# A change to a kernel

A Trainium2 kernel in raw Bass. Each change is traced through the code before it is run; then its result is given, and at the end why.

## The inputs

From the reference program:

~~~python
kernel_name = 'mk_sandwich_d1_jaxref_r8_29bc3e'
~~~

The reference program's inputs, by name, type and shape:

~~~text
L0_attn_hidden_states: float32 [2, 1024, 512]
L0_attn_w_in: float32 [1284, 512]
L0_attn_conv_w: float32 [768, 4]
L0_attn_conv_b: float32 [768]
L0_attn_A_log: float32 [4]
L0_attn_D: float32 [4]
L0_attn_dt_bias: float32 [4]
L0_attn_w_out: float32 [512, 512]
L0_attn_ln1_w: float32 [512]
L0_attn_ln2_w: float32 [512]
L0_attn_gate_w: float32 [1792, 512]
L0_attn_up_w: float32 [1792, 512]
L0_attn_down_w: float32 [512, 1792]
L0_ffn_lora_A: float32 [8, 16, 512]
L0_ffn_lora_B: float32 [8, 512, 16]
L0_ffn_W: float32 [512, 512]
L0_ffn_bias: float32 [512]
L0_ffn_lora_weights: float32 [8]
~~~

## The kernel

This version passes the check below. Parts that the changes do not touch are left out, as marked.

~~~python
from contextlib import ExitStack
import concourse.bass as bass
from concourse import mybir
F32 = mybir.dt.float32
F32R = mybir.dt.float32r
ALU = mybir.AluOpType
ACT = mybir.ActivationFunctionType
P = 128
EPS = 1e-5
BATCH, SEQ, D_MODEL = 2, 1024, 512
HEADS, STATE, TAPS = 4, 128, 4
D_INNER = 512
# ... lines 13 to 17 left out
TILES = 4
BT = TILES * P
BLOCKS = BATCH * SEQ // BT
CPB = TILES // BATCH
CW = CPB * P
FT = INTER // P
ORDER = [b * CPB + c for c in range(CPB) for b in range(BATCH)]
CONV = 2 + HEADS
# ... lines 26 to 30 left out
IN_AT = [[9, 10], [0, 1, 2], [3, 4, 5], [6, 7, 8]]
CONV_AT = [[], [1], [2, 3, 4], [5, 6]]
# ... lines 33 to 35 left out
        self.sem = ctx.enter_context(nc.semaphore(name))
        self.per = per
        self.base = SEED if seeded else 0
    def at(self, block, n=None):
        return (block + self.base) * self.per + (self.per if n is None else n)
# ... lines 41 to 50 left out
def state_space_phase(nc, x, w_in, w_out, conv_w, conv_b, a_log, d_skip, dt_bias, ln1, h_scratch):
    with ExitStack() as ctx:
        def sb(name, shape, dt=F32):
            return ctx.enter_context(nc.sbuf_tensor(name, shape, dt))
# ... lines 55 to 64 left out
        raw = sb("raw", [P, CONV, BATCH, TAPS - 1 + CW])
        CX = CONV * BT
        cx = sb("cx", [P, 2 * CX])
# ... lines 68 to 85 left out
        s_hi, s_lo = sb("s_hi", [P, 2, HEADS, P], F32R), sb("s_lo", [P, 2, HEADS, P], F32R)
        y32 = sb("y32", [P, HEADS, P])
        y_hi, y_lo = sb("y_hi", [P, HEADS, P], F32R), sb("y_lo", [P, HEADS, P], F32R)
        ident, upper = sb("ident", [P, P]), sb("upper", [P, P])
        after_f, ones_f = xb32[:, 0, :], xb32[:, 1, :]
        after, ones = sb("after", [P, P], F32R), sb("ones", [P, P], F32R)
        ln1_sb, cw_sb, cb_sb = sb("ln1_sb", [P, KD]), sb("cw_sb", [P, CONV, TAPS]), sb("cb_sb", [P, CONV])
        head_sb = sb("head_sb", [P, 3, HEADS])
        neg_a = sb("neg_a", [P, HEADS])
# ... lines 95 to 101 stand in the diff
        dtraw = sb("dtraw", [P, TILES, 2 * HEADS])
        dtt = sb("dtt", [P, 8, DH])
        dtv, a_hi, a_lo = sb("dtv", [P, DH]), sb("a_hi", [P, DH], F32R), sb("a_lo", [P, DH])
        wd = sb("wd", [P, HEADS])
        p_in = [psum("p_in0"), psum("p_in1")]
        p_tr, p_d, p_s, p_y, p_st, p_o = (psum(n) for n in ("p_tr", "p_d", "p_s", "p_y", "p_st", "p_o"))
        ln1_in, par_in, wout_in = (sig(n, 1, False) for n in ("ln1_in", "par_in", "wout_in"))
        win_in = [sig(f"win_in{k}", 1, False) for k in range(KD)]
        x_in = sig("x_in", 32, False)
# ... lines 111 to 117 left out
        dve = {n: sig(n, per) for n, per in dict(
            bn_made=TILES, mean_var=TILES, normed=TILES, zt_lo_made=TILES, tap=4 * CONV, hist=1,
            dt_abs=1, dt_step=14, dt_tail=4, dt_ready=1, xb_copied=4, xb_lo_made=4, wd_made=4, xs_made=4,
            t1=4, t2=4, att_made=4, s_lo_made=4, s_updated=4, y_gated=4, y_lo_made=4, xhat=4, h_made=4).items()}
        act = {n: sig(n, per) for n, per in dict(
            zt_hi_made=TILES, in_out=NG, silu_made=CONV, dt_exp=1, dec_made=4, ecs_made=4, c_hi_made=4, b_hi_made=4,
            xb_hi_made=4, att_hi_made=4, cp_hi_made=4, xs_hi_made=4, s_hi_made=4, y_hi_made=4).items()}
        pool = {n: sig(n, per) for n, per in dict(
            ln_step=11, ln_scale=1, r_made=4, mdt_made=4, c_lo_made=4, b_lo_made=4, att_lo_made=4, cp_made=4,
# ... lines 127 to 132 left out
        def cxs(i, first, count):
            return cx[:, bass.ds((i % 2) * CX + first, count)]
# ... lines 135 to 147 left out
        def _(sp):
# ... lines 149 to 168 left out
            sp.dma_start(cw_sb[:], conv_w).then_inc(par_in.sem, 16)
            sp.dma_start(cb_sb[:], conv_b).then_inc(par_in.sem, 16)
            for n, src in enumerate((a_log, d_skip, dt_bias)):
                sp.dma_start(head_sb[:, n, :], src).then_inc(par_in.sem, 16)
# ... lines 173 to 176 left out
            def body(i, first, more):
                if more:
                    sp.wait_ge(s["zt_ps"].sem, s["zt_ps"].at(i))
                    load_x(i + 1)
                if not first:
                    for q in range(1, TILES):
                        store_and_load(i - 1, q)
                if more:
# ... lines 185 to 195 left out
        def _(t):
            for v in pe.values():
                v.seed(t)
            def turn(j):
                for u in range(TILES):
                    t.wait_ge(s["normed"].sem, s["normed"].at(j, u + 1))
                    if u == 0:
                        t.wait_ge(s["in_out"].sem, s["in_out"].at(j - 1))
                    if u >= 2:
                        t.wait_ge(s["zt_lo_made"].sem, s["zt_lo_made"].at(j, u - 1))
                    for k in range(KD):
                        ins = nc.tensor.transpose(p_in[u % 2][:, k * P:(k + 1) * P], xin[:, u, k * P:(k + 1) * P], ident[:, :])
                    ins.then_inc(s["zt_ps"].sem, 1)
            def project(j, groups):
                for g in groups:
# ... lines 211 to 232 left out
            def front(i, q):
# ... lines 234 to 242 left out
                t.wait_ge(s["c_hi_made"].sem, s["c_hi_made"].at(i, q + 1))
# ... lines 244 to 246 left out
                t.wait_ge(s["t2"].sem, s["t2"].at(i, q))
# ... lines 248 to 253 left out
            def back(i, q):
# ... lines 255 to 274 left out
                ins.then_inc(s["y_ps"].sem, 1)
            def output(i, q):
                t.wait_ge(wo_lo_made.sem, wo_lo_made.at(0, 1))
                t.wait_ge(s["y_hi_made"].sem, s["y_hi_made"].at(i, q + 1))
                t.wait_ge(s["y_lo_made"].sem, s["y_lo_made"].at(i, q + 1))
                t.wait_ge(s["h_made"].sem, s["h_made"].at(i, q))
                n = 0
                for h in range(HEADS):
                    for l, r in split_passes(y_hi, y_lo, wo_hi, wo_lo):
# ... lines 284 to 306 stand in the diff
            t.wait_ge(wi_lo_pool.sem, wi_lo_pool.at(0, 2))
            project(0, IN_AT[1] + IN_AT[2] + IN_AT[3])
            body(0, True, True)
# ... lines 310 to 316 stand in the diff
        def _(a):
            for v in act.values():
                v.seed(a)
            def turn(j):
                for u in range(TILES):
                    a.wait_ge(s["zt_ps"].sem, s["zt_ps"].at(j, u + 1))
                    if u == 0:
                        a.wait_ge(s["in_ps"].sem, s["in_ps"].at(j - 1))
                    nc.scalar.copy(zt_hi[:, :, u * P:(u + 1) * P],
                                   p_in[u % 2][:, :].rearrange("p (k t) -> p k t", k=KD)).then_inc(s["zt_hi_made"].sem, 1)
            def evacuate(j, groups):
                for g in groups:
                    kind, _, n = IN_GROUPS[g]
                    a.wait_ge(s["in_ps"].sem, s["in_ps"].at(j, g + 1))
                    if kind == "dt":
                        a.wait_ge(s["dt_abs"].sem, s["dt_abs"].at(j - 1))
                        ins = nc.scalar.copy(dtraw[:, :, :].rearrange("p u e -> p (u e)"), p_in[g % 2][:, 0:TILES * 2 * HEADS])
                    elif kind == "conv":
                        a.wait_ge(s["hist"].sem, s["hist"].at(j - 1))
                        ins = nc.scalar.copy(raw[:, n, :, TAPS - 1:], p_in[g % 2][:, :].rearrange("p (b t) -> p b t", b=BATCH))
                    else:
                        ins = nc.scalar.activation(zs[:, bass.ds((j % 2) * ZS + n * BT, BT)], p_in[g % 2][:, :], ACT.Silu)
                    ins.then_inc(s["in_out"].sem, 1)
            def dt_exp(j):
                a.wait_ge(s["dt_abs"].sem, s["dt_abs"].at(j))
                nc.scalar.activation(dtt[:, 2, :], dtt[:, 1, :], ACT.Exp, scale=-1.0).then_inc(s["dt_exp"].sem, 1)
            def silu(j, first, count):
# ... lines 344 to 354 stand in the diff
                a.wait_ge(s["s_updated"].sem, s["s_updated"].at(i, q - 1))
                nc.scalar.copy(flat(s_hi[:, q % 2, :, :]), flat(state[:, b, :, :])).then_inc(s["s_hi_made"].sem, 1)
                a.wait_ge(s["d_ps"].sem, s["d_ps"].at(i, q + 1))
                a.wait_ge(s["t1"].sem, s["t1"].at(i, q))
                nc.scalar.activation(flat(dec[:, :, :]), p_d[:, :], ACT.Exp).then_inc(s["dec_made"].sem, 1)
                a.wait_ge(s["tr_ps"].sem, s["tr_ps"].at(i, q + 1))
                nc.scalar.copy(xb_hi[:, q % 2, :, :].rearrange("p n t -> p (n t)"), p_tr[:, 0:2 * P]).then_inc(s["xb_hi_made"].sem, 1)
                a.wait_ge(s["cs_ps"].sem, s["cs_ps"].at(i, q + 1))
                a.wait_ge(s["s_decayed"].sem, s["s_decayed"].at(i, q))
                nc.scalar.activation(flat(ecs[:, :, :]), p_d[:, :], ACT.Exp).then_inc(s["ecs_made"].sem, 1)
            def halves(i, q):
                a.wait_ge(s["xs_made"].sem, s["xs_made"].at(i, q + 1))
                a.wait_ge(s["st_ps"].sem, s["st_ps"].at(i, q))
                nc.scalar.copy(flat(xs_hi[:, :, :]), flat(xs32[:, :, :])).then_inc(s["xs_hi_made"].sem, 1)
                a.wait_ge(s["cp_made"].sem, s["cp_made"].at(i, q + 1))
                nc.scalar.copy(flat(cp_hi[:, q % 2, :, :]), flat(cp32[:, :, :])).then_inc(s["cp_hi_made"].sem, 1)
                a.wait_ge(s["att_made"].sem, s["att_made"].at(i, q + 1))
                nc.scalar.copy(flat(att_hi[:, q % 2, :, :]), flat(att32[:, :, :])).then_inc(s["att_hi_made"].sem, 1)
            def back(i, q):
# ... lines 374 to 406 stand in the diff
                back(i, 1)
                prepare(i, 3)
                if more:
                    evacuate(i + 1, IN_AT[2][1:])
            wv = cx[:, 0:KD * D_PROJ].rearrange("p (k n) -> p k n", k=KD)
            def split_w(k):
                a.wait_ge(win_scaled.sem, win_scaled.at(0, k + 1))
                nc.scalar.copy(wi_hi[:, k, :], wv[:, k, 0:NW])
                nc.scalar.copy(wdt[:, k, 0:HEADS], wv[:, k, NW:D_PROJ]).then_inc(wi_hi_made.sem, 1)
            for k in range(KD):
                split_w(k)
            turn(0)
            a.wait_ge(par_in.sem, par_in.at(0, 5 * 16))
            nc.scalar.activation(neg_a[:, :], head_sb[:, 0, :], ACT.Exp).then_inc(neg_a_made.sem, 1)
            evacuate(0, IN_AT[1][:1])
            dt_exp(0)
            evacuate(0, IN_AT[1][1:])
            evacuate(0, IN_AT[2])
# ... lines 425 to 433 stand in the diff
            body(BLOCKS - 1, False, False)
            last = BLOCKS - 1
            front(last, 3)
            halves(last, 3)
            back(last, 2)
            back(last, 3)
        @block.gpsimd
        def _(g):
# ... lines 442 to 447 left out
            nc.gpsimd.memset(mhalf[:, :], -0.5).then_inc(consts.sem, 1)
# ... lines 449 to 452 left out
                                    pattern=[[1, P]], channel_multiplier=-1).then_inc(consts.sem, 1)
            nc.gpsimd.affine_select(out=after_f, in_=after_f, compare_op=ALU.is_gt, fill=0.0, base=0,
                                    pattern=[[-1, P]], channel_multiplier=1).then_inc(mask_made.sem, 1)
            g.wait_ge(mask_made.sem, mask_made.at(0, 5))
            nc.gpsimd.tensor_copy(after[:, :], after_f).then_inc(consts.sem, 1)
            nc.gpsimd.tensor_copy(ones[:, :], ones_f).then_inc(consts.sem, 1)
            def norm_scales(j):
                g.wait_ge(s["mean_var"].sem, s["mean_var"].at(j))
# ... lines 461 to 486 stand in the diff
                if q == 0:
                    g.wait_ge(s["dt_ready"].sem, s["dt_ready"].at(i))
                g.wait_ge(s["cs_ps"].sem, s["cs_ps"].at(i, q))
                nc.gpsimd.tensor_tensor(r_hi[:, :, :], over_heads(upper[:, :]), per_head(a_hi[:, hs].bitcast(F32)), ALU.mult)
                nc.gpsimd.tensor_tensor(r_lo[:, :, :], over_heads(upper[:, :]), per_head(a_lo[:, hs]), ALU.mult)\
                    .then_inc(s["r_made"].sem, 1)
                g.wait_ge(s["t1"].sem, s["t1"].at(i, q))
                nc.gpsimd.tensor_tensor(mdt[:, :, :], over_heads(upper[:, :]), per_head(dtv[:, hs]), ALU.mult)\
# ... lines 495 to 498 left out
                g.wait_ge(s["c_hi_made"].sem, s["c_hi_made"].at(i, q + 1))
# ... lines 500 to 502 left out
            def front(i, q):
# ... lines 504 to 513 left out
                                        flat(cp_hi[:, q % 2, :, :].bitcast(F32)), ALU.subtract).then_inc(s["cp_lo_made"].sem, 1)
                g.wait_ge(s["att_hi_made"].sem, s["att_hi_made"].at(i, q + 1))
                nc.gpsimd.tensor_tensor(flat(att_lo[:, q % 2, :, :]), flat(att32[:, :, :]),
                                        flat(att_hi[:, q % 2, :, :].bitcast(F32)), ALU.subtract).then_inc(s["att_lo_made"].sem, 1)
                g.wait_ge(s["s_lo_made"].sem, s["s_lo_made"].at(i, q + 1))
                decay = ecs[:, :, P - 1:P].broadcast_to([P, HEADS, P])
                nc.gpsimd.tensor_tensor(state[:, u // CPB, :, :], state[:, u // CPB, :, :], decay, ALU.mult)\
                    .then_inc(s["s_decayed"].sem, 1)
            def body(i, first, more):
# ... lines 523 to 534 stand in the diff
                prepare(i, 3)
            g.wait_ge(consts.sem, consts.at(0, 5))
            norm_scales(0)
            wv = cx[:, 0:KD * D_PROJ].rearrange("p (k n) -> p k n", k=KD)
            for k in range(1, KD, 2):
                g.wait_ge(wi_hi_made.sem, wi_hi_made.at(0, k + 1))
                nc.gpsimd.tensor_tensor(wi_lo[:, k, :], wv[:, k, 0:NW], wi_hi[:, k, :].bitcast(F32), ALU.subtract)\
                    .then_inc(wi_lo_pool.sem, 1)
            g.wait_ge(wo_hi_made.sem, wo_hi_made.at(0, 1))
            nc.gpsimd.tensor_tensor(flat(wo_lo[:, :, :]), zs[:, ZS:ZS + HEADS * D_MODEL], flat(wo_hi[:, :, :].bitcast(F32)),
                                    ALU.subtract).then_inc(wo_lo_made.sem, 1)
            prepare(0, 0)
# ... lines 547 to 550 left out
            front(BLOCKS - 1, 3)
        @block.vector
        def _(v):
            for e in dve.values():
                e.seed(v)
            def stats(j):
                v.wait_ge(x_in.sem, x_in.at(j))
                v.wait_ge(s["ln_scale"].sem, s["ln_scale"].at(j - 1))
                for u in range(TILES):
                    nc.vector.bn_stats(bn[:, u, :], xin[:, u, :]).then_inc(s["bn_made"].sem, 1)
                for u in range(TILES):
                    v.wait_ge(s["bn_made"].sem, s["bn_made"].at(j, u + 1))
                    waits_apart(v, passed_vector)
                    nc.vector.bn_aggr(mv[:, u, :], bn[:, u, :]).then_inc(s["mean_var"].sem, 1)
            def normalise(j):
                v.wait_ge(s["ln_scale"].sem, s["ln_scale"].at(j))
                for u in range(TILES):
                    nc.vector.tensor_scalar(xin[:, u, :], xin[:, u, :], lz[:, 0, u:u + 1], lz[:, 1, u:u + 1],
                                            ALU.mult, ALU.add).then_inc(s["normed"].sem, 1)
            def turn(j):
                for u in range(TILES):
                    v.wait_ge(s["zt_hi_made"].sem, s["zt_hi_made"].at(j, u + 1))
                    cols = slice(u * P, (u + 1) * P)
                    nc.vector.tensor_tensor(zt_lo[:, :, cols], p_in[u % 2][:, :].rearrange("p (k t) -> p k t", k=KD),
                                            zt_hi[:, :, cols].bitcast(F32), ALU.subtract).then_inc(s["zt_lo_made"].sem, 1)
            def convolve(j, groups):
                for g in groups:
                    n = IN_GROUPS[g][2]
                    acc = cxs(j, n * BT, BT).rearrange("p (b t) -> p b t", b=BATCH)
                    v.wait_ge(s["in_out"].sem, s["in_out"].at(j, g + 1))
                    if g == 1:
                        v.wait_ge(s["cp_made"].sem, s["cp_made"].at(j - 2))
                    waits_apart(v, passed_vector)
                    nc.vector.tensor_scalar(acc, raw[:, n, :, 0:CW], cw_sb[:, n, 0:1], cb_sb[:, n:n + 1],
                                            ALU.mult, ALU.add).then_inc(s["tap"].sem, 1)
                    for k in range(1, TAPS):
                        v.wait_ge(s["tap"].sem, s["tap"].at(j, (g - 1) * TAPS + k))
                        waits_apart(v, passed_vector)
                        nc.vector.scalar_tensor_tensor(out=acc, in0=raw[:, n, :, k:k + CW], scalar=cw_sb[:, n, k:k + 1],
                                                       in1=acc, op0=ALU.mult, op1=ALU.add).then_inc(s["tap"].sem, 1)
            def keep_history(j):
                v.wait_ge(s["tap"].sem, s["tap"].at(j))
                nc.vector.tensor_copy(raw[:, :, :, 0:TAPS - 1].rearrange("p n b t -> p (n b) t"),
                                      raw[:, :, :, CW:].rearrange("p n b t -> p (n b) t")).then_inc(s["hist"].sem, 1)
            xd, ax, ed, t3, t4, t5, t6, t7 = (dtt[:, n, :] for n in range(8))
            dt_tail = s["dt_tail"]
            def chain(j, n, ins):
                ins.then_inc(s["dt_step"].sem, 1)
                v.wait_ge(s["dt_step"].sem, s["dt_step"].at(j, n))
            def dt_start(j):
                v.wait_ge(s["in_out"].sem, s["in_out"].at(j, 1))
                x3 = xd.rearrange("p (u h) -> p u h", u=TILES)
                bias = head_sb[:, 2:3, :].broadcast_to([P, TILES, HEADS])
                chain(j, 1, nc.vector.tensor_tensor(x3, dtraw[:, :, 0:HEADS], dtraw[:, :, HEADS:], ALU.add))
                chain(j, 2, nc.vector.tensor_tensor(x3, x3, bias, ALU.add))
                nc.vector.scalar_tensor_tensor(out=ax, in0=xd, scalar=-1.0, in1=xd, op0=ALU.mult, op1=ALU.max)\
                    .then_inc(s["dt_abs"].sem, 1)
            def dt_finish(j):
                v.wait_ge(s["dt_exp"].sem, s["dt_exp"].at(j))
                chain(j, 3, nc.vector.tensor_scalar(t3, ed, 2.0, None, ALU.add))
                chain(j, 4, nc.vector.reciprocal(t4, t3))
                chain(j, 5, nc.vector.tensor_tensor(t5, ed, t4, ALU.mult))
                chain(j, 6, nc.vector.tensor_tensor(t6, t5, t5, ALU.mult))
# ... lines 614 to 616 left out
                for c in reversed(terms[:-1]):
                    v.wait_ge(s["dt_step"].sem, s["dt_step"].at(j, n))
                    nc.vector.scalar_tensor_tensor(out=t7, in0=t7, scalar=c, in1=t6, op0=ALU.add, op1=ALU.mult)\
# ... lines 620 to 622 left out
                nc.vector.scalar_tensor_tensor(out=t7, in0=t7, scalar=1.0, in1=t5, op0=ALU.add, op1=ALU.mult)\
# ... lines 624 to 626 left out
            def dt_write(j):
                v.wait_ge(s["mdt_made"].sem, s["mdt_made"].at(j - 1))
                v.wait_ge(s["wd_made"].sem, s["wd_made"].at(j - 1))
                nc.vector.tensor_scalar(t3, xd, 0.0, None, ALU.max).then_inc(dt_tail.sem, 1)
                v.wait_ge(dt_tail.sem, dt_tail.at(j, 1))
                nc.vector.scalar_tensor_tensor(out=dtv[:, :], in0=t7, scalar=2.0, in1=t3, op0=ALU.mult, op1=ALU.add)\
                    .then_inc(dt_tail.sem, 1)
                v.wait_ge(dt_tail.sem, dt_tail.at(j, 2))
                nc.vector.scalar_tensor_tensor(
                    out=t4.rearrange("p (u h) -> p u h", u=TILES), in0=dtv[:, :].rearrange("p (u h) -> p u h", u=TILES),
                    scalar=-1.0, in1=neg_a[:, :].rearrange("p (o h) -> p o h", o=1).broadcast_to([P, TILES, HEADS]),
                    op0=ALU.mult, op1=ALU.mult).then_inc(dt_tail.sem, 1)
                v.wait_ge(dt_tail.sem, dt_tail.at(j, 3))
                nc.vector.tensor_copy(a_hi[:, :], t4).then_inc(dt_tail.sem, 1)
                v.wait_ge(dt_tail.sem, dt_tail.at(j, 4))
                nc.vector.tensor_tensor(a_lo[:, :], t4, a_hi[:, :].bitcast(F32), ALU.subtract).then_inc(s["dt_ready"].sem, 1)
# ... lines 643 to 649 stand in the diff
                nc.vector.tensor_copy(xb32[:, :, :], cxs(i, 0, 2 * BT).rearrange("p (n t) -> p n t", n=2)[:, :, u * P:(u + 1) * P])\
                    .then_inc(s["xb_copied"].sem, 1)
            def take_state(i, q):
                v.wait_ge(s["s_hi_made"].sem, s["s_hi_made"].at(i, q + 1))
                nc.vector.tensor_tensor(flat(s_lo[:, q % 2, :, :]), flat(state[:, ORDER[q] // CPB, :, :]),
                                        flat(s_hi[:, q % 2, :, :].bitcast(F32)), ALU.subtract).then_inc(s["s_lo_made"].sem, 1)
            def front(i, q):
                u = ORDER[q]
                v.wait_ge(s["xb_hi_made"].sem, s["xb_hi_made"].at(i, q + 1))
# ... lines 659 to 672 left out
                nc.vector.tensor_tensor(flat(att32[:, :, :]), flat(dec[:, :, :]), flat(mdt[:, :, :]), ALU.mult)\
                    .then_inc(s["t1"].sem, 1)
                v.wait_ge(s["t1"].sem, s["t1"].at(i, q + 1))
                v.wait_ge(s["sc_ps"].sem, s["sc_ps"].at(i, q + 1))
                nc.vector.tensor_tensor(flat(att32[:, :, :]), p_s[:, :], flat(att32[:, :, :]), ALU.mult)\
                    .then_inc(s["t2"].sem, 1)
                v.wait_ge(s["t2"].sem, s["t2"].at(i, q + 1))
                for h in range(HEADS):
                    ins = nc.vector.scalar_tensor_tensor(out=att32[:, h, :], in0=ident[:, :], scalar=head_sb[:, 1, h:h + 1],
                                                         in1=att32[:, h, :], op0=ALU.mult, op1=ALU.add)
                ins.then_inc(s["att_made"].sem, 1)
            def back(i, q):
                b = ORDER[q] // CPB
                v.wait_ge(s["st_ps"].sem, s["st_ps"].at(i, q + 1))
                v.wait_ge(s["s_decayed"].sem, s["s_decayed"].at(i, q + 1))
                sv = flat(state[:, b, :, :])
                nc.vector.tensor_tensor(sv, p_st[:, :], sv, ALU.add).then_inc(s["s_updated"].sem, 1)
                v.wait_ge(s["y_ps"].sem, s["y_ps"].at(i, q + 1))
                v.wait_ge(s["y_hi_made"].sem, s["y_hi_made"].at(i, q))
                v.wait_ge(s["y_lo_made"].sem, s["y_lo_made"].at(i, q))
                waits_apart(v, passed_vector)
                j, u = (i, ORDER[q]) if q >= 0 else (i - 1, ORDER[q + TILES])
                nc.vector.tensor_tensor(y32[:, :, :], p_y[:, :].rearrange("p (h t) -> p h t", h=HEADS), z_of(j, u), ALU.mult)\
                    .then_inc(s["y_gated"].sem, 1)
# ... lines 697 to 700 left out
            def output(i, q):
                j, n = (i, q) if q >= 0 else (i - 1, q + TILES)
                u = ORDER[n]
                v.wait_ge(xr_in[u].sem, xr_in[u].at(j))
                waits_apart(v, passed_vector)
                keep = lnk[:, bass.ds(j * 2 * TILES, 2 * TILES)]
                nc.vector.tensor_scalar(xr[:, u, :], xr[:, u, :], keep[:, u:u + 1], keep[:, TILES + u:TILES + u + 1],
                                        ALU.mult, ALU.add).then_inc(s["xhat"].sem, 1)
                v.wait_ge(s["xhat"].sem, s["xhat"].at(i, q + 1))
                v.wait_ge(s["o_ps"].sem, s["o_ps"].at(i, q + 1))
                nc.vector.tensor_tensor(xr[:, u, :], p_o[:, :], xr[:, u, :], ALU.add).then_inc(s["h_made"].sem, 1)
            def rest(i, q, before=2):
                if before:
                    back(i, q - 1)
                if before > 1:
                    output(i, q - 2)
                if before:
                    low_y(i, q - 1)
            def body(i, first, more):
                if not first:
                    take_state(i - 1, 3)
# ... lines 722 to 755 stand in the diff
            stats(0)
            v.wait_ge(ln1_in.sem, ln1_in.at(0, 16))
            wv = cx[:, 0:KD * D_PROJ].rearrange("p (k n) -> p k n", k=KD)
            def scale_w(k):
                v.wait_ge(win_in[k].sem, win_in[k].at(0, 16))
                nc.vector.tensor_scalar(wv[:, k, :], wv[:, k, :], ln1_sb[:, k:k + 1], None, ALU.mult).then_inc(win_scaled.sem, 1)
            def low_w(k):
                v.wait_ge(wi_hi_made.sem, wi_hi_made.at(0, k + 1))
                if k % 2 == 0:
                    nc.vector.tensor_tensor(wi_lo[:, k, :], wv[:, k, 0:NW], wi_hi[:, k, :].bitcast(F32), ALU.subtract)
                nc.vector.tensor_tensor(wdt[:, k, HEADS:], wv[:, k, NW:D_PROJ], wdt[:, k, 0:HEADS].bitcast(F32), ALU.subtract)\
                    .then_inc(wi_lo_made.sem, 1)
            scale_w(0)
            scale_w(1)
            low_w(0)
            scale_w(2)
            scale_w(3)
            normalise(0)
            low_w(1)
# ... lines 775 to 791 stand in the diff
            body(BLOCKS - 1, False, False)
            last = BLOCKS - 1
            take_state(last, 3)
            front(last, 3)
            rest(last, 3)
            back(last, 3)
            output(last, 2)
            low_y(last, 3)
            output(last, 3)
def mlp_phase(nc, x, ln2, gate, up, down, lora_a, lora_b, w_ffn, ffn_bias, lora_coef, h_scratch, out):
    with ExitStack() as ctx:
        def sb(name, shape, dt=F32):
            return ctx.enter_context(nc.sbuf_tensor(name, shape, dt))
# ... lines 805 to 829 left out
        mhalf = sb("mhalf2", [P, TILES])
# ... lines 831 to 836 left out
        par_in, lora_in, wt_in = (sig(n, 1, False) for n in ("par2_in", "lora_in", "wt_in"))
# ... lines 838 to 846 left out
        act = {n: sig(n, per) for n, per in dict(
            silu_made=FT, m_hi_made=FT, gu_hi_made=FT, dn_hi_made=FT, z2_hi_made=TILES, z3_hi_made=TILES).items()}
# ... lines 849 to 861 left out
        def zts(t, j, first, count):
            return t[:, bass.ds((j % 2) * ZT + first, count)]
# ... lines 864 to 871 left out
        def _(sp):
# ... lines 873 to 895 left out
            sp.dma_start(ln2_sb[:, :], ln2).then_inc(par_in.sem, 16)
# ... lines 897 to 907 left out
            def body(j, tail, more):
# ... lines 909 to 911 left out
                if more:
                    load_tile(j + 1, 0)
                for u in range(TILES):
                    if more and u + 1 < TILES:
# ... lines 916 to 929 left out
        def _(t):
# ... lines 931 to 938 left out
            def turn_z3(j, u, more):
                t.wait_ge(s["z3_made"].sem, s["z3_made"].at(j, u + 1))
                t.wait_ge(s["z3_lo_made"].sem, s["z3_lo_made"].at(j, u))
                if more:
# ... lines 943 to 976 left out
            def body(j, tail, more):
                t.wait_ge(s["z2_lo_made"].sem, s["z2_lo_made"].at(j))
                for f in range(FT):
                    t.wait_ge(s["gu_hi_made"].sem, s["gu_hi_made"].at(j, f + 1))
                    t.wait_ge(s["gu_lo_made"].sem, s["gu_lo_made"].at(j, f + 1))
                    t.wait_ge(s["silu_made"].sem, s["silu_made"].at(j, f))
# ... lines 983 to 994 left out
                    if tail and f in Z3_AT:
                        turn_z3(j - 1, Z3_AT[f], more)
                    if tail and f in F_AT:
                        linear(j - 1, F_AT[f])
                    if more and f in F_AT:
# ... lines 1000 to 1014 left out
        def _(a):
# ... lines 1016 to 1036 left out
            def body(j, tail, more):
                for f in range(FT):
                    if f < FT - 1:
                        split_gu(j, f, f + 1)
                    elif more:
# ... lines 1042 to 1045 left out
                    if more and f - 1 in F_AT:
# ... lines 1047 to 1049 left out
                    nc.scalar.activation(g32[:, :], p_g[:, :], ACT.Silu).then_inc(s["silu_made"].sem, 1)
# ... lines 1051 to 1067 left out
        def _(g):
            for v in pool.values():
                v.seed(g)
            nc.gpsimd.memset(mhalf[:, :], -0.5).then_inc(consts.sem, 1)
# ... lines 1072 to 1076 left out
            def chain(step, made, j, n0, row, cols, rms):
                mean, var = mv[:, row, cols, 0], mv[:, row, cols, 1]
                t0, t1, t2, t3 = (tmp[:, row, n, cols] for n in range(4))
                def then(n, ins):
                    ins.then_inc(step.sem, 1)
                    g.wait_ge(step.sem, step.at(j, n0 + n))
                    waits_apart(g, passed_pool)
                if rms:
                    then(1, nc.gpsimd.tensor_tensor(t0, mean, mean, ALU.mult))
                    then(2, nc.gpsimd.tensor_tensor(t1, t0, var, ALU.add))
                    then(3, nc.gpsimd.tensor_scalar(t2, t1, EPS, 1.0, ALU.add, ALU.mult))
                    nc.gpsimd.tensor_tensor(scl[:, row, 0, cols], t2, mhalf[:, cols], ALU.pow).then_inc(made.sem, 1)
                else:
                    then(1, nc.gpsimd.tensor_scalar(t2, var, EPS, 1.0, ALU.add, ALU.mult))
                    then(2, nc.gpsimd.tensor_tensor(scl[:, row, 0, cols], t2, mhalf[:, cols], ALU.pow))
                    then(3, nc.gpsimd.tensor_tensor(t0, mean, scl[:, row, 0, cols], ALU.mult))
                    nc.gpsimd.tensor_scalar(scl[:, row, 1, cols], t0, -1.0, 1.0, ALU.mult, ALU.mult).then_inc(made.sem, 1)
            def split_lo(j, n, f):
                cols = slice(f * P, (f + 1) * P)
                g.wait_ge(s["gu_hi_made"].sem, s["gu_hi_made"].at(j, n))
                for w in range(2):
                    ins = nc.gpsimd.tensor_tensor(gu_lo[:, f % 2, :, w, :], w_gu[:, :, w, cols],
                                                  gu_hi[:, f % 2, :, w, :].bitcast(F32), ALU.subtract)
                ins.then_inc(s["gu_lo_made"].sem, 1)
            def norm_h(j, u):
# ... lines 1102 to 1104 left out
                chain(s["st_h"], s["sc_h"], j, 3 * u, H, slice(u, u + 1), True)
            def end(j, u):
                g.wait_ge(s["n3_made"].sem, s["n3_made"].at(j, u + 1))
                nc.gpsimd.tensor_tensor(fo[:, :], fo[:, :], x1[:, u, :], ALU.add).then_inc(s["out_made"].sem, 1)
            def norm_3(j, u):
                g.wait_ge(s["mv_3"].sem, s["mv_3"].at(j, u + 1))
                waits_apart(g, passed_pool)
                chain(s["st_3"], s["sc_3"], j, 3 * u, N3, slice(u, u + 1), False)
            def norm_1(j):
# ... lines 1114 to 1116 left out
                chain(s["st_1"], s["sc_1"], j, 0, N1, slice(0, TILES), False)
            def first_sum(j):
                g.wait_ge(x1_in.sem, x1_in.at(j))
                for u in range(TILES):
                    g.wait_ge(s["n1_made"].sem, s["n1_made"].at(j, u + 1))
                    nc.gpsimd.tensor_tensor(x1[:, u, :], x1[:, u, :], hr[:, u, :], ALU.add).then_inc(s["x1_made"].sem, 1)
            def norm_2(j):
# ... lines 1124 to 1126 left out
                chain(s["st_2"], s["sc_2"], j, 0, N2, slice(0, TILES), False)
            def body(j, tail, more):
                for f in range(FT):
                    if f < FT - 1:
                        split_lo(j, f + 2, f + 1)
                    elif more:
# ... lines 1133 to 1144 left out
                    if more and f in Z3_AT:
# ... lines 1146 to 1163 left out
        def _(v):
            for e in dve.values():
                e.seed(v)
            def stats(src, row, u, bn_sig, mv_sig, j):
                nc.vector.bn_stats(bn[:, row, u, :], src).then_inc(bn_sig.sem, 1)
                v.wait_ge(bn_sig.sem, bn_sig.at(j, u + 1))
                waits_apart(v, passed_vector)
                nc.vector.bn_aggr(mv[:, row, u, :], bn[:, row, u, :]).then_inc(mv_sig.sem, 1)
            def scaled(dst, src, row, u):
                return nc.vector.tensor_scalar(dst, src, scl[:, row, 0, u:u + 1], scl[:, row, 1, u:u + 1], ALU.mult, ALU.add)
            def scale_weights(c):
                v.wait_ge(piece_in[c].sem, piece_in[c].at(0, 48))
                v.wait_ge(par_in.sem, par_in.at(0, 16))
# ... lines 1177 to 1184 left out
            def norm_h(j, u):
                v.wait_ge(hz_in[u % 2].sem, hz_in[u % 2].at(j, 16 * (u // 2 + 1)))
                v.wait_ge(s["sc_h"].sem, s["sc_h"].at(j - 1, u + 1))
                stats(hz[:, u % 2, :], H, u, s["bn_h"], s["mv_h"], j)
# ... lines 1189 to 1196 left out
            def sums(j):
# ... lines 1198 to 1200 left out
                for u in range(TILES):
                    nc.vector.tensor_tensor(hr[:, u, :], p_m[u][:, :], hr[:, u, :], ALU.add).then_inc(s["h2_made"].sem, 1)
            def first_stats(j):
                for u in range(TILES):
                    v.wait_ge(s["h2_made"].sem, s["h2_made"].at(j, u + 1))
                    stats(hr[:, u, :], N1, u, s["bn_1"], s["mv_1"], j)
# ... lines 1207 to 1210 left out
            def second_stats(j):
                v.wait_ge(s["sc_2"].sem, s["sc_2"].at(j - 1))
                for u in range(TILES):
                    v.wait_ge(s["x1_made"].sem, s["x1_made"].at(j, u + 1))
                    stats(x1[:, u, :], N2, u, s["bn_2"], s["mv_2"], j)
# ... lines 1216 to 1224 left out
            def linear(j, u):
                v.wait_ge(s["f_ps"].sem, s["f_ps"].at(j, u + 1))
                v.wait_ge(out_done.sem, out_done.at(j, 16 * u))
                nc.vector.tensor_tensor(fo[:, :], p_f[:, :], bias[:, :], ALU.add).then_inc(s["f_made"].sem, 1)
                v.wait_ge(s["f_made"].sem, s["f_made"].at(j, u + 1))
                v.wait_ge(s["sc_3"].sem, s["sc_3"].at(j - 1, u + 1))
                stats(fo[:, :], N3, u, s["bn_3"], s["mv_3"], j)
# ... lines 1232 to 1234 left out
            def body(j, tail, more):
                for f in range(FT):
# ... lines 1237 to 1248 left out
                    if more and f - 1 in F_AT:
                        turn_z2(j + 1, F_AT[f - 1])
                    v.wait_ge(s["u_ps"].sem, s["u_ps"].at(j, f + 1))
                    v.wait_ge(s["silu_made"].sem, s["silu_made"].at(j, f + 1))
# ... lines 1253 to 1258 left out
                    if not tail:
                        if f % PIECE == 0 and f // PIECE + 1 < PIECES:
                            scale_weights(f // PIECE + 1)
                        if f in LORA_AT:
# ... lines 1263 to 1265 left out
                            nc.vector.tensor_tensor(x1[:, k, :], p_f[:, :], x1[:, k, :], ALU.add).then_inc(lora_added.sem, 1)
# ... lines 1267 to 1279 left out
                    if more:
# ... lines 1281 to 1311 left out
def kernel(**inputs):
# ... lines 1313 to 1318 left out
    arrays = {
# ... lines 1320 to 1322 left out
        "conv_w": a["conv_w"].reshape(CONV, P, TAPS).transpose(1, 0, 2),
        "conv_b": columns(a["conv_b"], CONV),
# ... lines 1325 to 1341 left out
~~~

## The check

Each version is built for the chip and then run in the instruction-level simulator with its race detector on. The run must end, and the outputs must be finite and agree with the reference within bounds. A version can fail by a data race, a semaphore race, a deadlock, NaN or inf, wrong values, a read of memory that it has not written, or a refusal by the build. The simulator fills memory that was never written with NaN and refuses most reads of bytes that still belong to an earlier tile.

## Change 1, to the kernel above

~~~diff
--- before.py
+++ after.py
@@ -95,7 +95,7 @@
         mhalf = sb("mhalf", [P, TILES])
         bn = sb("bn", [P, TILES, 6])
         mv = sb("mv", [P, TILES, 2])
-        lt = sb("lt", [P, 6, TILES])
+        lt = sb("lt", [P, 8, TILES])
         lz = sb("lz", [P, 2, TILES])
         lnk = sb("lnk", [P, BLOCKS * 2 * TILES])
         DH = TILES * HEADS
@@ -284,23 +284,32 @@
                         ins = nc.tensor.matmul(p_o[:, :], l[:, h, :], r[:, h, :], start=(n == 0), stop=(n == 3 * HEADS - 1))
                         n += 1
                 ins.then_inc(s["o_ps"].sem, 1)
-            def step(i, q, extra=None, before=2):
-                front(i, q)
-                if before:
-                    back(i, q - 1)
-                if extra:
-                    extra()
-                if before:
-                    output(i, q - 1)
-            def turn_and_project(j, groups):
-                turn(j)
-                project(j, groups)
             def body(i, first, more):
                 if not first:
-                    step(i - 1, 3, lambda: project(i, IN_AT[3]))
-                step(i, 0, lambda: project(i, IN_AT[0]), 0 if first else 2)
-                step(i, 1, (lambda: turn_and_project(i + 1, IN_AT[1])) if more else None)
-                step(i, 2, (lambda: project(i + 1, IN_AT[2])) if more else None)
+                    front(i - 1, 3)
+                    back(i - 1, 2)
+                    project(i, IN_AT[3])
+                    output(i - 1, 2)
+                project(i, IN_AT[0][:1])
+                if not first:
+                    back(i, -1)
+                front(i, 0)
+                project(i, IN_AT[0][1:])
+                if not first:
+                    output(i, -1)
+                if more:
+                    turn(i + 1)
+                    project(i + 1, IN_AT[1][:1])
+                front(i, 1)
+                back(i, 0)
+                if more:
+                    project(i + 1, IN_AT[1][1:])
+                output(i, 0)
+                front(i, 2)
+                back(i, 1)
+                if more:
+                    project(i + 1, IN_AT[2])
+                output(i, 1)
             t.wait_ge(consts.sem, consts.at(0, 5))
             turn(0)
             t.wait_ge(wi_lo_made.sem, wi_lo_made.at(0, KD))
@@ -310,7 +319,9 @@
             with nc.tensor.Fori(1, BLOCKS - 1) as i:
                 body(i, False, True)
             body(BLOCKS - 1, False, False)
-            step(BLOCKS - 1, 3)
+            front(BLOCKS - 1, 3)
+            back(BLOCKS - 1, 2)
+            output(BLOCKS - 1, 2)
             back(BLOCKS - 1, 3)
             output(BLOCKS - 1, 3)
         @block.scalar
@@ -344,11 +355,17 @@
                 a.wait_ge(s["tap"].sem, s["tap"].at(j, TAPS * (first + count)))
                 part = cxs(j, first * BT, count * BT)
                 nc.scalar.activation(part, part, ACT.Silu).then_inc(s["silu_made"].sem, count)
-            def prepare(i, q):
+            def prepare_b(i, q):
                 a.wait_ge(s["sc_ps"].sem, s["sc_ps"].at(i, q))
                 a.wait_ge(s["xb_copied"].sem, s["xb_copied"].at(i, q + 1))
                 nc.scalar.copy(b_hi[:, :], xb32[:, 1, :]).then_inc(s["b_hi_made"].sem, 1)
+            def prepare_c(i, q):
+                if q == 0:
+                    a.wait_ge(s["silu_made"].sem, s["silu_made"].at(i))
                 nc.scalar.copy(c_hi[:, :, :], c_of(i, ORDER[q])).then_inc(s["c_hi_made"].sem, 1)
+            def prepare(i, q):
+                prepare_b(i, q)
+                prepare_c(i, q)
             def front(i, q):
                 b = ORDER[q] // CPB
                 a.wait_ge(s["y_ps"].sem, s["y_ps"].at(i, q - 1))
@@ -374,33 +391,39 @@
                 a.wait_ge(s["y_gated"].sem, s["y_gated"].at(i, q + 1))
                 a.wait_ge(s["o_ps"].sem, s["o_ps"].at(i, q))
                 nc.scalar.copy(flat(y_hi[:, :, :]), flat(y32[:, :, :])).then_inc(s["y_hi_made"].sem, 1)
+            def activate(j):
+                silu(j, 0, 4)
+                prepare_b(j, 0)
+                silu(j, 4, 1)
+                silu(j, 5, 1)
+                prepare_c(j, 0)
             def body(i, first, more):
                 if not first:
                     front(i - 1, 3)
                     halves(i - 1, 3)
+                    evacuate(i, IN_AT[3][:1])
                     back(i - 1, 2)
-                    evacuate(i, IN_AT[3])
-                    silu(i, 0, 4)
-                    silu(i, 4, 2)
-                    prepare(i, 0)
-                front(i, 0)
-                halves(i, 0)
+                    evacuate(i, IN_AT[3][1:])
+                    activate(i)
                 evacuate(i, IN_AT[0][:1])
                 if not first:
                     back(i, -1)
+                front(i, 0)
+                halves(i, 0)
                 prepare(i, 1)
                 evacuate(i, IN_AT[0][1:])
+                if more:
+                    turn(i + 1)
+                    evacuate(i + 1, IN_AT[1][:1])
                 front(i, 1)
+                if more:
+                    dt_exp(i + 1)
                 halves(i, 1)
-                if more:
-                    turn(i + 1)
                 back(i, 0)
                 prepare(i, 2)
                 if more:
-                    evacuate(i + 1, IN_AT[1])
+                    evacuate(i + 1, IN_AT[1][1:])
                 front(i, 2)
-                if more:
-                    dt_exp(i + 1)
                 halves(i, 2)
                 if more:
                     evacuate(i + 1, IN_AT[2][:1])
@@ -425,9 +448,7 @@
             a.wait_ge(wout_in.sem, wout_in.at(0, 16))
             nc.scalar.copy(flat(wo_hi[:, :, :]), zs[:, ZS:ZS + HEADS * D_MODEL]).then_inc(wo_hi_made.sem, 1)
             evacuate(0, IN_AT[3])
-            silu(0, 0, 4)
-            silu(0, 4, 2)
-            prepare(0, 0)
+            activate(0)
             body(0, True, True)
             with nc.scalar.Fori(1, BLOCKS - 1) as i:
                 body(i, False, True)
@@ -461,26 +482,33 @@
                 g.wait_ge(s["normed"].sem, s["normed"].at(j - 1))
                 waits_apart(g, passed_pool)
                 mean, var = mv[:, :, 0], mv[:, :, 1]
-                ve, rstd, t1, t2, t3, r1 = (lt[:, n, :] for n in range(6))
+                ve, rstd, t1, t2, t3, r1, m1, m2 = (lt[:, n, :] for n in range(8))
                 keep = lnk[:, bass.ds(j * 2 * TILES, 2 * TILES)]
-                step = [0]
-                def chain(ins):
-                    step[0] += 1
+                n = [0]
+                def do(ins):
+                    n[0] += 1
                     ins.then_inc(s["ln_step"].sem, 1)
-                    g.wait_ge(s["ln_step"].sem, s["ln_step"].at(j, step[0]))
+                def after_all():
+                    g.wait_ge(s["ln_step"].sem, s["ln_step"].at(j, n[0]))
                     waits_apart(g, passed_pool)
-                chain(nc.gpsimd.tensor_scalar(ve, var, EPS, 1.0, ALU.add, ALU.mult))
-                chain(nc.gpsimd.tensor_tensor(rstd, ve, mhalf[:, :], ALU.pow))
-                chain(nc.gpsimd.tensor_tensor(t1, var, rstd, ALU.mult))
-                chain(nc.gpsimd.tensor_tensor(t2, t1, rstd, ALU.mult))
-                chain(nc.gpsimd.tensor_scalar(t3, t2, EPS, 1.0, ALU.add, ALU.mult))
-                chain(nc.gpsimd.tensor_tensor(r1, t3, mhalf[:, :], ALU.pow))
-                chain(nc.gpsimd.tensor_tensor(t1, mean, rstd, ALU.mult))
-                chain(nc.gpsimd.tensor_scalar(t2, t1, -1.0, 1.0, ALU.mult, ALU.mult))
-                chain(nc.gpsimd.tensor_tensor(lz[:, 0, :], rstd, r1, ALU.mult))
-                chain(nc.gpsimd.tensor_tensor(lz[:, 1, :], t2, r1, ALU.mult))
-                chain(nc.gpsimd.tensor_copy(keep[:, 0:TILES], rstd))
-                nc.gpsimd.tensor_copy(keep[:, TILES:2 * TILES], t2).then_inc(s["ln_scale"].sem, 1)
+                do(nc.gpsimd.tensor_scalar(ve, var, EPS, 1.0, ALU.add, ALU.mult))
+                after_all()
+                do(nc.gpsimd.tensor_tensor(rstd, ve, mhalf[:, :], ALU.pow))
+                after_all()
+                do(nc.gpsimd.tensor_tensor(t1, var, rstd, ALU.mult))
+                do(nc.gpsimd.tensor_tensor(m1, mean, rstd, ALU.mult))
+                after_all()
+                do(nc.gpsimd.tensor_tensor(t2, t1, rstd, ALU.mult))
+                do(nc.gpsimd.tensor_scalar(m2, m1, -1.0, 1.0, ALU.mult, ALU.mult))
+                after_all()
+                do(nc.gpsimd.tensor_scalar(t3, t2, EPS, 1.0, ALU.add, ALU.mult))
+                do(nc.gpsimd.tensor_copy(keep[:, 0:TILES], rstd))
+                after_all()
+                do(nc.gpsimd.tensor_tensor(r1, t3, mhalf[:, :], ALU.pow))
+                do(nc.gpsimd.tensor_copy(keep[:, TILES:2 * TILES], m2))
+                after_all()
+                do(nc.gpsimd.tensor_tensor(lz[:, 0, :], rstd, r1, ALU.mult))
+                nc.gpsimd.tensor_tensor(lz[:, 1, :], m2, r1, ALU.mult).then_inc(s["ln_scale"].sem, 1)
             def prepare(i, q):
                 u = ORDER[q]
                 hs = slice(u * HEADS, (u + 1) * HEADS)
@@ -523,12 +551,10 @@
                 if not first:
                     front(i - 1, 3)
                     prepare(i, 0)
-                    if more:
-                        norm_scales(i + 1)
+                if more:
+                    norm_scales(i + 1)
                 front(i, 0)
                 prepare(i, 1)
-                if first:
-                    norm_scales(i + 1)
                 front(i, 1)
                 prepare(i, 2)
                 front(i, 2)
@@ -643,7 +669,7 @@
             def prepare(i, q):
                 u = ORDER[q]
                 if q == 0:
-                    v.wait_ge(s["silu_made"].sem, s["silu_made"].at(i))
+                    v.wait_ge(s["silu_made"].sem, s["silu_made"].at(i, 2))
                 v.wait_ge(s["tr_ps"].sem, s["tr_ps"].at(i, q))
                 v.wait_ge(s["b_lo_made"].sem, s["b_lo_made"].at(i, q))
                 waits_apart(v, passed_vector)
@@ -722,34 +748,34 @@
                     front(i - 1, 3)
                     rest(i - 1, 3)
                     dt_write(i)
-                    convolve(i, CONV_AT[3])
+                    convolve(i, CONV_AT[3][:-1])
+                    prepare(i, 0)
+                    convolve(i, CONV_AT[3][-1:])
                     keep_history(i)
-                    if more:
-                        stats(i + 1)
-                    prepare(i, 0)
+                if more:
+                    stats(i + 1)
+                if not first:
+                    rest(i, 0)
                 take_state(i, 0)
                 front(i, 0)
-                rest(i, 0, 0 if first else 2)
                 prepare(i, 1)
                 if more:
-                    if first:
-                        stats(i + 1)
                     normalise(i + 1)
+                if more:
+                    turn(i + 1)
+                    dt_start(i + 1)
                 take_state(i, 1)
                 front(i, 1)
-                if more:
-                    turn(i + 1)
                 rest(i, 1, 1 if first else 2)
                 prepare(i, 2)
                 if more:
-                    dt_start(i + 1)
+                    dt_finish(i + 1)
                     convolve(i + 1, CONV_AT[1])
                 take_state(i, 2)
                 front(i, 2)
                 rest(i, 2)
                 prepare(i, 3)
                 if more:
-                    dt_finish(i + 1)
                     convolve(i + 1, CONV_AT[2])
             nc.vector.memset(raw[:, :, :, 0:TAPS - 1], 0.0).then_inc(zeroed.sem, 1)
             nc.vector.memset(state[:, :, :, :], 0.0).then_inc(zeroed.sem, 1)
@@ -775,17 +801,18 @@
             low_w(2)
             low_w(3)
             turn(0)
+            v.wait_ge(par_in.sem, par_in.at(0, 5 * 16))
             dt_start(0)
-            v.wait_ge(par_in.sem, par_in.at(0, 5 * 16))
             v.wait_ge(neg_a_made.sem, neg_a_made.at(0, 1))
             v.wait_ge(zeroed.sem, zeroed.at(0, 2))
             v.wait_ge(wi_lo_made.sem, wi_lo_made.at(0, KD))
             v.wait_ge(wi_lo_pool.sem, wi_lo_pool.at(0, 2))
             dt_finish(0)
             dt_write(0)
-            convolve(0, range(1, 1 + CONV))
+            convolve(0, range(1, CONV))
+            prepare(0, 0)
+            convolve(0, [CONV])
             keep_history(0)
-            prepare(0, 0)
             body(0, True, True)
             with nc.vector.Fori(1, BLOCKS - 1) as i:
                 body(i, False, True)
~~~

### Trace

1. Hunks in order.
 - `lt` grows from 6 to 8 rows of `TILES`.
 - PE: `step` and `turn_and_project` become an explicit order in `body`. `back(i, -1)` now precedes `front(i, 0)`, and `turn(i + 1)` plus group 0 precede `front(i, 1)`. This touches `p_in`, `p_y`, `p_st` and `p_o`. The PE tail is the same calls written out.
 - ACT: `prepare` splits into `prepare_b` and `prepare_c`, with a new wait on `silu_made`. `activate` uses three silus. `body` is reordered.
 - Pool: `norm_scales` is rescheduled with rows `m1`, `m2` and fewer waits. It now always precedes `front(i, 0)`.
 - DVE: `prepare(i, 0)` waits `silu_made.at(i, 2)` and runs before the last convolution. `rest(i, 0)` precedes `take_state(i, 0)`. `turn`, `dt_start` and `dt_finish` move. In the prologue the `par_in` wait moves up.

2. `ln_step` has `ln_step=11`. The `do` calls number ve 1, rstd 2, t1 3, m1 4, t2 5, m2 6, t3 7, keep 8, r1 9, keep 10, lz0 11, and lz1 increments `ln_scale`. That is 11, so the next block's first wait is for 11 more plus 1. The waits are at 1, 2, 4, 6, 8 and 10. rstd reads ve after 1; t1 and m1 read rstd after 2; t2 and m2 read them after 4; t3 reads t2 after 6; r1 reads t3 after 8; lz0 and lz1 read r1 and m2 after 10. Every read follows its write, and `m1`, `m2` are written before use.

3. Does DVE see `lz[:, 0, :]`, when only lz1 carries `ln_scale`? Lz0 is no longer waited for. The Trainium skill's GPSIMD page says each Q7 core starts instruction N+1 after its own share of N, and that an instruction completes when all eight cores are done with writes landed. A completed lz1 therefore implies a completed lz0. `keep` writes 8 and 10 are covered by waits. For reuse, `normed.at(j - 1)` protects `lz`, and `ln_scale.at(j - 1)` protects `mv`, whose last readers are operations 3 and 4. The scratch rows are rewritten only after the next block's waits. Closed.

4. Silu counts: `silu_made` has per=6. `silu(j, 0, 4)` waits tap 16 and adds 4; the others wait 20 and 24 and add 1 each. DVE's threshold of 2 is met by the first increment alone, which covers slots 0 to 3. DVE copies `cxs(i, 0, 2 * BT)`, slots 0 and 1. Slots 4 and 5 are written meanwhile, but they are disjoint bytes.

5. Who orders the C copy? `c_of` is not printed. Its copy now runs after `a.wait_ge(s["silu_made"].sem, s["silu_made"].at(i))`, all 6, so any slot is finished. Pool takes c_lo after `c_hi_made`. The overwrite of `c_hi` still follows the `sc_ps` wait in `prepare_b`. For q = 1 to 3 the pair is the old `prepare`.

6. Could DVE and ACT hang over `activate`? In block i, DVE runs group 5 (tap 20), `prepare(i, 0)`, then group 6 (tap 24). ACT evacuates 6, 7 and 8 and runs the four-slot silu (groups 1 to 4, convolved earlier). `prepare_b` waits `xb_copied`, which DVE posts right after that silu. Slot 4 has tap 20, and slot 5 gets tap 24 because DVE went on. In the prologue, `range(1, CONV)` is 1 to 5, then `prepare(0, 0)`, then `[CONV]`. No cycle. The masks kept in `xb32` were copied before PE passed `consts` 5, and the silu follows from PE's projection.

7. Block start on the other engines. ACT evacuates 6 after `halves(i - 1, 3)`, whose `st_ps.at(i-1, 3)` comes from PE `back(i - 1, 2)`, placed before `project(i, IN_AT[3])`. Group 8 reuses group 6's bank, free by then. ACT `back(i - 1, 2)` needs `y_gated`, made in DVE `rest(i - 1, 3)`. PE's `output(i - 1, 2)` needs `h_made.at(i-1, 2)`, also made there.

8. Is `back(i, -1)` before `front(i, 0)` circular? PE `back` uses products of (i-1, 3): Pool `front(i - 1, 3)` and ACT `halves(i - 1, 3)`, both earlier in their streams. DVE `rest(i, 0)` waits `y_ps.at(i, 0)`, from that PE `back`, and `o_ps.at(i, -1)`, from `output(i - 1, 2)`, earlier on PE. Its `low_y(i, -1)` needs ACT `back(i, -1)`, after `activate` and group 9; both depend only on earlier DVE and PE work. ACT `front(i, 0)` then needs PE `front(i, 0)`, and DVE `take_state(i, 0)` needs ACT. The engines agree in order.

9. Is `norm_scales(i + 1)` early enough and fed? It waits `mean_var(i + 1)`, from DVE `stats(i + 1)`, placed before `take_state(i, 0)`. `stats` waits `x_in`, loaded by SP after `zt_ps.at(i)` at the start of its body, before its stores. For block 0 the same holds: `stats(1)` is DVE's first call. In the last block all three are under `if more`.

10. `turn(i + 1)`: PE's first wait is `in_out.at(i)`, all 11 groups; ACT evacuates group 10 just before its own `turn`. Group 10 needs `halves(i, 0)` and `prepare(i, 1)`, both fed by DVE `front(i, 0)` and `prepare(i, 1)`, which precede `normalise`. DVE `turn` follows `normalise`; the third and fourth transposes wait its `zt_lo_made`. The bank pair passes PE, ACT, DVE in sequence. Then group 0 goes PE, ACT, DVE `dt_start`. Project's inner waits are left out; nothing before the next evacuation is scheduled behind DVE `front(i, 1)`.

11. `dt` rows: `dt_start(i + 1)` overwrites `xd` after `dt_write(i)`, earlier on DVE with its waits. ACT `dt_exp` follows `dt_abs`, posted before DVE reaches `take_state(i, 1)`, so ACT's `front(i, 1)` before it does no harm. `dt_finish` waits `dt_exp`. `dtraw` is refilled after `dt_abs.at(j - 1)`. The moved `par_in` wait now precedes the `head_sb` bias read.

12. Does DVE read z before group 10 is evacuated? `back(i, 0)` reads block i. With `more`, `dt_start(i + 1)` waits `in_out(i+1, 1)`. Without it, `take_state(i, 1)` waits an ACT copy placed after group 10. ScalarE is strict FIFO per the Trainium skill's PSUM page, and the copy itself sits behind waits on PE. Ordered.

13. Later part: PE `project(i+1, [1, 2])` needs group 0 out and the turn banks drained, both done. `output(i, 0)` needs `low_y(i, 0)` from `rest(i, 1)`, with ACT `back(i, 0)` after `halves(i, 1)`. Group 5 reuses group 3's bank, evacuated before ACT `back(i, 1)`. `convolve(i+1, [1])` waits `cp_made.at(i-1)`, already posted. SP's stores follow `h_made` in unchanged order.

14. No fault was found. The riskiest new access is the early xb copy before the last convolution; it closes on `silu_made.at(i, 2)`, met only by the four-slot silu. The residue is the unprinted waits inside `project` and the fronts. Forecast: it passes.

Verdict before the run: it passes the check (chance of passing: 88 in 100).

### Result

The version passed the check.

## Why change 1 passed

A near version failed with a data race:

~~~text
RaceCondition: Single-core race (core 0)
READ(cx) without proper synchronization with prior op WRITE(cx) which is Activation instruction #27, but this READ is only synchronized with Activation instructions through #25.
Prior Instruction I-1673 : ACT Activation wait:S[tap]>=68 out=[dt.float32@cx_set+2048:[[6144, 128], [1, 512]]] in=[dt.float32@cx_set+2048:[[6144, 128], [1, 512]], 0, 1, 0] func=ActivationFunctionType.Silu  update:S[silu_made]++1
Current Instruction I-1676 : ACT TensorCopy out=[dt.float32r@c_hi_set:[[512, 128], [1, 512]]] in=[dt.float32@cx_set+1024:[[6144, 128], [512, 4], [1, 128]]]  update:S[c_hi_made]++1
~~~

From that version to this one:

~~~diff
--- before.py
+++ after.py
@@ -361,4 +361,6 @@
                 nc.scalar.copy(b_hi[:, :], xb32[:, 1, :]).then_inc(s["b_hi_made"].sem, 1)
             def prepare_c(i, q):
+                if q == 0:
+                    a.wait_ge(s["silu_made"].sem, s["silu_made"].at(i))
                 nc.scalar.copy(c_hi[:, :, :], c_of(i, ORDER[q])).then_inc(s["c_hi_made"].sem, 1)
             def prepare(i, q):
@@ -751,17 +753,17 @@
                     convolve(i, CONV_AT[3][-1:])
                     keep_history(i)
-                take_state(i, 0)
                 if more:
                     stats(i + 1)
                 if not first:
                     rest(i, 0)
+                take_state(i, 0)
                 front(i, 0)
                 prepare(i, 1)
                 if more:
                     normalise(i + 1)
-                take_state(i, 1)
                 if more:
                     turn(i + 1)
                     dt_start(i + 1)
+                take_state(i, 1)
                 front(i, 1)
                 rest(i, 1, 1 if first else 2)
~~~

The easiest place to break was the C copy in `prepare_c(i, 0)`. It follows the silus of slots 4 and 5 on the same engine.

The near version's message gives the bytes. The copy reads `cx_set+1024` with `[512, 4], [1, 128]`, which is the first 128 columns of slots 2, 3, 4 and 5. I-1673 writes `cx_set+2048` for 512 elements, which is slot 4. The copy was synchronized only through #25 and the silu is #27. #25 is likely the four-slot silu, reached through `xb_copied`. The rule comes from the message: the checker wants a wait even between two Activation instructions.

This version adds `a.wait_ge(s["silu_made"].sem, s["silu_made"].at(i))`, which needs all 6 increments (4 + 1 + 1), so slots 2 to 5 are complete. DVE's copy of slots 0 and 1 needs only `at(i, 2)`, which the four-slot silu meets alone.

The second hunk also matters, by the code. With `take_state(i, 0)` ahead of `rest(i, 0)`, DVE would wait for ACT `front(i, 0)`. That stands behind ACT `back(i, -1)`, which needs the `y_gated` made in `rest(i, 0)`. With `take_state(i, 1)` ahead of `turn(i + 1)`, a second cycle runs through `zt_lo_made`. Both cycles are not run.

The trace in hindsight. Step 5 decided it: it closed the C copy on the wait for all 6 increments, the line the near version lacked. One clause is false: step 10 calls `in_out.at(i)` PE's first wait in `turn(i + 1)`, but the code waits for `normed` before it. The order that step 10 draws still holds, since DVE `normalise(i + 1)` comes before DVE `turn(i + 1)`. Step 14 named the xb copy as the riskiest access, while the near run broke on the C copy.

Step 5 worked without the left-out `c_of`; the message now shows it as slots 2 to 5. Steps 8 and 10 traced the orders that the second hunk sets. Step 10 and step 14 left the waits inside `project` and the fronts open; the pass settles these for the simulator. Step 12 rested partly on ScalarE being strict FIFO, and step 3 on each Q7 core's order; the run raised no fault there, which settles nothing about the chip.

To carry over. When one activation is split into several and a later copy on the same engine reads across them, check for a wait on the full count of their completions, not only on the first part. When calls are reordered, check each engine's wait against the other engines' new order.
